# Weight rows split between DVE and ScalarE, regrouped lagging pairs, and the first layer norm moved to GpSimd and interleaved with the layer-1 product loop

A Trainium2 kernel in raw Bass, reviewed for correctness before it was run.

## The reference

~~~python
import numpy as np
import jax
import jax.numpy as jnp
def _softmax(x, axis=-1):
    return jax.nn.softmax(x, axis=axis)
def _gelu(x):
    return jax.nn.gelu(x, approximate=True)
def _silu(x):
    return jax.nn.silu(x)
def _sigmoid(x):
    return jax.nn.sigmoid(x)
def _layernorm(x, axis=-1, eps=1e-05):
    m = jnp.mean(x, axis=axis, keepdims=True)
    v = jnp.var(x, axis=axis, keepdims=True)
    return (x - m) / jnp.sqrt(v + eps)
def _scatter_add(tgt, idx, src, axis=0):
    return tgt.at[idx].add(src)
def _segment_sum(src, seg, n):
    return jax.ops.segment_sum(src, seg, n)
kernel_name = 'mk_gnn_resnorm_d2_gnn_r32_a7e0e7'
def setup_inputs(seed: int=0):
    np.random.seed(seed)
    _w = jnp.asarray
    def _rec_inputs():
        import jax
        import jax.numpy as jnp
        _gk = jax.random.key(seed)
        x = -0.0002117 + 1 * jax.random.normal(jax.random.fold_in(_gk, 1), (3125, 256), jnp.float32)
        src = jax.random.randint(jax.random.fold_in(_gk, 2), (50000,), 0, 3125, jnp.int32)
        dst = jnp.minimum((3125 * jax.random.uniform(jax.random.fold_in(_gk, 3), (50000,)) ** 2.0).astype(jnp.int32), 99999)
        _o = jnp.argsort(dst, stable=True)
        src = src[_o]
        dst = dst[_o]
        edge_weight = jax.random.uniform(jax.random.fold_in(_gk, 13), (50000,), jnp.float32, 0.0, 1)
        return (x, src, dst, edge_weight)
    x, src, dst, edge_weight = _rec_inputs()
    def _L0_gnn_setup():
        import jax, jax.numpy as jnp
        import numpy as np
        N_NODES = 3125
        N_EDGES = 100000
        D_IN = 256
        D_OUT = 256
        key = jax.random.key(seed)
        k1, k2, k3, k4, k5 = jax.random.split(key, 5)
        X = jax.random.normal(k1, (N_NODES, D_IN), dtype=jnp.float32)
        edge_row = jax.random.randint(k2, (N_EDGES,), 0, N_NODES, dtype=jnp.int32)
        edge_col = jax.random.randint(k3, (N_EDGES,), 0, N_NODES, dtype=jnp.int32)
        edge_val = jax.random.uniform(k4, (N_EDGES,), dtype=jnp.float32)
        W = jax.random.normal(k5, (D_OUT, D_IN), dtype=jnp.float32) * (6.0 / (D_IN + D_OUT)) ** 0.5
        b = jnp.zeros((D_OUT,), dtype=jnp.float32)
        return {'X': X, 'edge_row': edge_row, 'edge_col': edge_col, 'edge_val': edge_val, 'W': W, 'b': b}
    _L0_gnn_all = _L0_gnn_setup()
    _L0_gnn_in = {k: v for k, v in _L0_gnn_all.items() if k in ('W', 'b')}
    del _L0_gnn_all
    def _L1_gnn_setup():
        import jax, jax.numpy as jnp
        import numpy as np
        N_NODES = 50000
        N_EDGES = 9375
        DIM = 256
        ALPHA = 0.1
        def gcn_layer(x0, x, edge_idx, W):
            src, dst = (edge_idx[0], edge_idx[1])
            msgs = x[src]
            agg = jax.ops.segment_sum(msgs, dst, num_segments=x.shape[0])
            deg = jax.ops.segment_sum(jnp.ones((src.shape[0],), x.dtype), dst, num_segments=x.shape[0])
            agg = agg / jnp.maximum(deg, 1.0)[:, None]
            h = ALPHA * x0 + (1.0 - ALPHA) * agg
            return h @ W
        key = jax.random.key(seed)
        k1, k2, k3 = jax.random.split(key, 3)
        x = jax.random.normal(k1, (N_NODES, DIM), dtype=jnp.float32)
        edge_idx = jax.random.randint(k2, (2, N_EDGES), 0, N_NODES, dtype=jnp.int64)
        W = jax.random.normal(k3, (DIM, DIM), dtype=jnp.float32) / np.sqrt(DIM)
        return {'drug_cell_pair_feature': x, 'edge_idx': edge_idx, 'W': W}
    _L1_gnn_all = _L1_gnn_setup()
    _L1_gnn_in = {k: v for k, v in _L1_gnn_all.items() if k in ('W',)}
    del _L1_gnn_all
    return {'x': x, 'src': src, 'dst': dst, 'edge_weight': edge_weight, 'L0_gnn_W': _L0_gnn_in['W'], 'L0_gnn_b': _L0_gnn_in['b'], 'L1_gnn_W': _L1_gnn_in['W']}
def reference(x, src, dst, edge_weight, L0_gnn_W, L0_gnn_b, L1_gnn_W):
    import jax
    import jax.numpy as jnp
    def _L0_gnn_ref(X, edge_row, edge_col, edge_val, W, b):
        import jax, jax.numpy as jnp
        import numpy as np
        N_NODES = 3125
        N_EDGES = 100000
        D_IN = 256
        D_OUT = 256
        msgs = edge_val[:, None] * X[edge_col]
        h = jax.ops.segment_sum(msgs, edge_row, num_segments=N_NODES)
        return h @ W.T + b
    def _L1_gnn_ref(drug_cell_pair_feature, edge_idx, W):
        import jax, jax.numpy as jnp
        import numpy as np
        N_NODES = 50000
        N_EDGES = 9375
        DIM = 256
        ALPHA = 0.1
        def gcn_layer(x0, x, edge_idx, W):
            src, dst = (edge_idx[0], edge_idx[1])
            msgs = x[src]
            agg = jax.ops.segment_sum(msgs, dst, num_segments=x.shape[0])
            deg = jax.ops.segment_sum(jnp.ones((src.shape[0],), x.dtype), dst, num_segments=x.shape[0])
            agg = agg / jnp.maximum(deg, 1.0)[:, None]
            h = ALPHA * x0 + (1.0 - ALPHA) * agg
            return h @ W
        x0 = drug_cell_pair_feature
        out = jax.nn.relu(gcn_layer(x0, x0, edge_idx, W))
        for _ in range(4):
            out = jax.nn.relu(gcn_layer(x0, out, edge_idx, W))
        return out
    edge_index = jnp.stack([src, dst])
    x = _layernorm(x + _L0_gnn_ref(x, src, dst, edge_weight, L0_gnn_W, L0_gnn_b), axis=-1)
    x = _layernorm(x + _L1_gnn_ref(x, edge_index, L1_gnn_W), axis=-1)
    return x
_drawn_inputs = setup_inputs
def setup_inputs(seed=0):
    import zlib
    import numpy as np
    out = dict(_drawn_inputs(seed))
    spreads = {'L0_gnn_b': (0.0, 0.306)}
    factors = {}
    for name, (base, spread) in spreads.items():
        noise = np.random.default_rng([zlib.crc32(name.encode()), seed]).standard_normal(out[name].shape)
        drawn = base * np.exp(spread * noise) if base else spread * noise
        out[name] = jnp.asarray(drawn.astype(out[name].dtype))
    for name, factor in factors.items():
        out[name] = (out[name] * factor).astype(out[name].dtype)
    return out
~~~

## The kernel before

This version passed the check below.

Parts that the change does not touch are left out, as marked.

~~~python
import concourse.bass as bass
from concourse import mybir
def gnn_resnorm_kernel(
    nc: bass.Bass,
    x: bass.AP,
    src: bass.AP,
    dst: bass.AP,
    edge_weight: bass.AP,
    W0: bass.AP,
    b0: bass.AP,
    W1: bass.AP,
    out: bass.AP,
):
    F32, F16, BF16, I32, U16 = (mybir.dt.float32, mybir.dt.float16, mybir.dt.bfloat16, mybir.dt.int32, mybir.dt.uint16)
    ALU, ACT, AX = mybir.AluOpType, mybir.ActivationFunctionType, mybir.AxisListType
    P = 128
    N, D = x.shape
    E = src.shape[0]
    NB = -(-N // P)
    TAIL = N - (NB - 1) * P
    KC = D // P
    WIN = 16
    WPB = P // WIN
    NW = NB * WPB
    NWP = NW + 2
    KM = 32
    ROW = 4 * P
    NR = -(-E // ROW)
    NCH = 4 * NR
    NCHP = NCH + 4
    REST = E - (NR - 1) * ROW
    HW = NW // 2
    ROUND = 1.5 * 2 ** 23
    FAR = 4095
    ALPHA, EPS, LAYERS = 0.1, 1e-5, 5
    Q = 2
    FURTHER = 2
    WL_DVE = 2
    G = 5
    assert NB % G == 0 and NB <= KM and KC == 2 and NW * WIN <= FAR and NCH - 1 + Q <= NCHP and LAYERS % 2 == 1
    at = [(nc.sbuf_base + 63) // 64 * 64]
    def place(name, shape, dtype, offset=None):
        size = 4 if dtype in (F32, I32) else 2
        for n in shape[1:]:
            size *= n
        size = (size + 31) // 32 * 32
        if offset is None:
            offset = at[0]
            at[0] += size
        return nc.alloc_sbuf_tensor_at(name, list(shape), dtype, offset=offset), offset + size
    adj_start = at[0]
    adj, adj_end = place("adj", (P, NB, NB, P), F16)
    BLOCK, WBLOCK, YBLOCK = NB * P * 2, 2 * NB * P * 2, 2 * D * 2
    LAG = (adj_end - adj_start - WBLOCK) // BLOCK - 1
    wadj1_start = adj_end - WBLOCK
    Y_IN = (wadj1_start - YBLOCK - adj_start) // BLOCK - 1
    y_start = wadj1_start - Y_IN * YBLOCK
    Y_GAP = WBLOCK // (YBLOCK // 2)
# ... lines 59 to 67 left out
    ZW = 2 * D + 2
# ... lines 69 to 119 left out
    assert o <= nc.sbuf_usable_end
    w1s, o = place("w1s", (P, KC, 2, D), F16, outT_end)
    outb, o = place("outb", (P, D), F32, o)
    pre, o = place("pre", (P, D), F32, o)
    base_ring, o = place("base_ring", (P, G, D), F32, o)
    w1 = base_ring[:, 0:KC, :]
    scale, o = place("scale", (P, 2), F32, o)
    stat, o = place("stat", (P, G, 6), F32, o)
    mean_var, o = place("mean_var", (P, NB, 2), F32, o)
    ln, o = place("ln", (P, 4, G), F32, o)
    rstd, o = place("rstd", (P, NB), F32, o)
    assert o <= nc.sbuf_usable_end
    x1_dram = nc.dram_tensor("x1_scratch", [P, NB, D], F32).ap()
    base_dram = nc.dram_tensor("base_scratch", [NB, P, D], F32).ap()
    ps = nc.alloc_psum_tensor("ps", [P, 8, 512], F32)
    CNT, WGT, TRB, L0B = 0, 2, (4, 7), 5
    AGG, ZB = 0, 6
    TB, TB_LAYERS = (5, 4), (5, 5)
    NPAIR = (NB + 1) // 2
    PAIRS = [range(k * NPAIR // WPB, (k + 1) * NPAIR // WPB) for k in range(WPB)]
    trh = [ps[:, bank, :].bitcast(F16).rearrange("p (s h c) -> p s h c", s=4, h=2)[:, 0:2] for bank in TRB]
    def sem(name):
        return nc.alloc_semaphore(name)
    edges_in, w0_in, w1_in, bias_in, x_in = sem("edges_in"), sem("w0_in"), sem("w1_in"), sem("bias_in"), sem("x_in")
    raw_cleared, tail_cleared, consts_made, dve_consts = sem("raw_cleared"), sem("tail_cleared"), sem("consts_made"), sem("dve_consts")
    dve_chain, pool_chain = sem("dve_chain"), sem("pool_chain")
    edges_split, edges_turned, w0_turned, w0_copied, w0_split, w1_copied, w1_split = (
        sem(n) for n in ("edges_split", "edges_turned", "w0_turned", "w0_copied", "w0_split", "w1_copied", "w1_split"))
    rows_made, rows_spread, win_found, win_turned, bounds_made = (
        sem(n) for n in ("rows_made", "rows_spread", "win_found", "win_turned", "bounds_made"))
    bias_added, tab_used = sem("bias_added"), sem("tab_used")
    x1_ready, turned, hi_split, lo_split, product, z_hi, z_lo = (
        sem(n) for n in ("x1_ready", "turned", "hi_split", "lo_split", "product", "z_hi", "z_lo"))
    scal_ready, lo_made, key_made, wh_made, wl_made, rows_used = (
        [[sem(f"{n}{side}{q}") for q in range(Q)] for side in ("_even", "_odd", "_further")]
        for n in ("scal_ready", "lo_made", "key_made", "wh_made", "wl_made", "rows_used"))
    cnt_copied, wgt_hi, wgt_copied = sem("cnt_copied"), sem("wgt_hi"), sem("wgt_copied")
    wadj_turned, wadjT_copied, l0_done, l0_added = (
        sem(n) for n in ("wadj_turned", "wadjT_copied", "l0_done", "l0_added"))
    var_ready, std_ready, base_written = sem("var_ready"), sem("std_ready"), sem("base_written")
    agg_done, deg_read, scale_made, agg_read, relu_done, normed = (
        sem(n) for n in ("agg_done", "deg_read", "scale_made", "agg_read", "relu_done", "normed"))
    base_stored = [sem(f"base_stored{j}") for j in range(G)]
    base_loaded = [sem(f"base_loaded{j}") for j in range(G)]
    x1_stored, x1_loaded, out_stored, ones_made = sem("x1_stored"), sem("x1_loaded"), sem("out_stored"), sem("ones_made")
    BIAS = {turned: 1, lo_split: 1, product: 1, z_hi: 1, z_lo: 1, hi_split: 1, x1_ready: 1,
            cnt_copied: 2, wgt_copied: 2, wgt_hi: 1, wadj_turned: 1, wadjT_copied: 1, l0_done: 1, l0_added: 1,
            agg_done: 1, deg_read: 1, scale_made: 1, agg_read: G, relu_done: 1, base_written: 1}
    step_sems = scal_ready, lo_made, key_made, wh_made, wl_made, rows_used
    BIAS.update({s: 1 for kind in step_sems for side in kind for s in side})
    def count(s, n):
        return BIAS[s] + n
    def start(eng, *sems):
        for s in sems:
            eng.sem_inc(s, BIAS[s])
    def slot_free(item, j):
        return item if j == 0 else item - 1
    def window_registers(eng, name):
        return [eng.alloc_register(f"{name}{i}") for i in range(8)]
    def load_windows(eng, regs, w, n=2):
        eng.load(regs[:4 * n], bounds[0:1, bass.ds(w + 1, n), 0:4].rearrange("o w k -> o (w k)"))
# ... lines 181 to 188 left out
    with nc.Block() as block:
        @block.sync
        def _(sp):
# ... lines 192 to 201 left out
            sp.wait_ge(tab_used, 1)
            sp.dma_start(w1, W1.rearrange("(c p) i -> p c i", p=P)).then_inc(w1_in, 16)
            for g in range(NB // G):
                sp.wait_ge(x1_ready, count(x1_ready, G * (g + 1)))
                sp.dma_start(x1_dram[:, g * G:(g + 1) * G, :], h[:, g * G:(g + 1) * G, :]).then_inc(x1_stored, 16)
            with sp.Fori(0, NB // G) as it:
                for j in range(G):
                    sp.wait_ge(base_written, count(base_written, it * G + j + 1))
                    sp.dma_start(base_dram[it * G + j], base_ring[:, j, :]).then_inc(base_stored[j], 16)
            for j in range(G):
                sp.wait_ge(base_stored[j], 16 * (NB // G))
            def load_bases(layer):
                with sp.Fori(0, NB // G) as it:
                    for j in range(G):
                        sp.wait_ge(agg_read, layer * NB + it * G + j + 1)
                        sp.dma_start(base_ring[:, j, :], base_dram[it * G + j]).then_inc(base_loaded[j], 16)
            with sp.Fori(0, LAYERS - 1) as layer:
# ... lines 219 to 223 left out
            for g in range(NB // G):
                sp.wait_ge(normed, g + 1)
                last = min((g + 1) * G, NB - 1)
                sp.dma_start(out[g * G * P:last * P, :].rearrange("(b p) d -> p b d", p=P),
                             h[:, g * G:last, :]).then_inc(out_stored, 16)
            sp.dma_start(out[(NB - 1) * P:N, :], h[0:TAIL, NB - 1, :]).then_inc(out_stored, 16)
            sp.wait_ge(out_stored, 16 * (NB // G + 1))
        @block.gpsimd
        def _(pool):
            chain = [0]
            def link(ins):
                chain[0] += 1
                ins.then_inc(pool_chain, 1)
                pool.wait_ge(pool_chain, chain[0])
            start(pool, *scal_ready[0], *scal_ready[1], *scal_ready[2])
            nc.gpsimd.memset(dst_raw[:], FAR).then_inc(raw_cleared, 1)
            nc.gpsimd.memset(src_raw[:], 0).then_inc(raw_cleared, 1)
            nc.gpsimd.memset(wgt_raw[:], 0.0).then_inc(raw_cleared, 1)
            nc.gpsimd.memset(h[:, NB - 1, :], 0.0).then_inc(tail_cleared, 1)
            for ident in (identf, identh):
                link(nc.gpsimd.memset(ident[:], 0.0))
                nc.gpsimd.affine_select(out=ident[:], in_=ident[:], compare_op=ALU.not_equal, fill=1.0, base=0,
                                        pattern=[[-1, P]], channel_multiplier=1).then_inc(consts_made, 1)
            nc.gpsimd.iota(iota_lo[:], pattern=[[1, P]], base=0, channel_multiplier=0,
                           allow_small_or_imprecise_dtypes=True).then_inc(consts_made, 1)
            nc.gpsimd.iota(iota_key[:], pattern=[[1, NB], [KM, WIN]], base=0, channel_multiplier=0,
                           allow_small_or_imprecise_dtypes=True).then_inc(consts_made, 1)
            link(nc.gpsimd.memset(win_key[:], 0.0))
            nc.gpsimd.iota(win_key[:, :, 0], pattern=[[WIN * KM, NWP]], base=0, channel_multiplier=0,
                           allow_small_or_imprecise_dtypes=True).then_inc(consts_made, 1)
            nc.gpsimd.iota(win_no[:], pattern=[[HW, 2]], base=0, channel_multiplier=1,
                           allow_small_or_imprecise_dtypes=True).then_inc(consts_made, 1)
            nc.gpsimd.iota(chunk_no[:, 0], pattern=[[1, 4], [4, NR]], base=-NCH, channel_multiplier=0,
                           allow_small_or_imprecise_dtypes=True).then_inc(consts_made, 1)
            nc.gpsimd.iota(chunk_no[:, 1], pattern=[[1, 4], [4, NR]], base=1, channel_multiplier=0,
                           allow_small_or_imprecise_dtypes=True).then_inc(consts_made, 1)
            pool.wait_ge(bias_in, 16)
            for i in range(NB):
                pool.wait_ge(turned, count(turned, i + 1))
                nc.gpsimd.tensor_tensor(out=h[:, i, :], in0=h[:, i, :], in1=bias[:], op=ALU.add).then_inc(bias_added, 1)
            pool.wait_ge(bounds_made, 1)
            regs = window_registers(pool, "pool_window")
            def window_scalars(w, pair, side, window):
                further, _, chunk0 = window
                shift = pool.snap(chunk0 + Q - further * Q)
                def one_step(s, before, this, step):
                    chunk = chunk0 if step is None else step * Q + shift
                    chunk = pool.snap(chunk.with_bounds(min_val=0, max_val=NCHP - Q))
                    for q in range(Q):
                        pool.wait_ge(key_made[s][q], before)
                        pool.wait_ge(wh_made[s][q], before)
                        pool.wait_ge(wl_made[s][q], before)
                        nc.gpsimd.tensor_tensor(out=scal[:, s, q, :], in0=tab[:, chunk + q, :], in1=win_key[:, w, :],
                                                op=ALU.subtract).then_inc(scal_ready[s][q], 1)
                all_steps(pool, pair, side, window, one_step)
            window_scalars(0, 0, 0, load_windows(pool, regs, 0, 1)[0])
            with pool.Fori(0, NW // 2) as pair:
                odd, even = load_windows(pool, regs, pair * 2 + 1)
                window_scalars(pair * 2 + 1, pair, 1, odd)
                window_scalars(pair * 2 + 2, pair + 1, 0, even)
            for q in range(Q):
                pool.wait_ge(scal_ready[0][q], NWP // 2 + 1)
            pool.nop().then_inc(tab_used, 1)
        def turn_item(item, j, source, tb=TB):
            nc.tensor.wait_ge(lo_split, count(lo_split, slot_free(item, j) if tb is TB else item))
            for k in range(KC):
                last = nc.tensor.transpose(ps[:, tb[j % 2], k * P:(k + 1) * P],
                                           source[:, k * P:(k + 1) * P], identf[:])
            last.then_inc(turned, 1)
        def multiply_item(item, j, weights):
            nc.tensor.wait_ge(lo_split, count(lo_split, item + 1))
            nc.tensor.wait_ge(z_lo, count(z_lo, slot_free(item, j)))
            n = 0
            for k in range(KC):
                for a, b in ((0, 0), (0, 1), (1, 0)):
                    last = nc.tensor.matmul(ps[:, ZB + j % 2, 0:D], outT[:, j % 2, a, k, :], weights[:, k, b, :],
# ... lines 300 to 308 left out
        def split_item_lo(item, j, tb=TB):
            s = j % 2
            nc.vector.wait_ge(hi_split, count(hi_split, item + 1))
            nc.vector.tensor_tensor(out=outT[:, s, 1].rearrange("p k c -> p (k c)"), in0=ps[:, tb[s], 0:D],
                                    in1=outT[:, s, 0].rearrange("p k c -> p (k c)"),
                                    op=ALU.subtract).then_inc(lo_split, 1)
        def keep_item_hi(item, j, dest):
            nc.scalar.wait_ge(product, count(product, item + 1))
            nc.scalar.activation(dest[:, 0:D], ps[:, ZB + j % 2, 0:D], ACT.Copy).then_inc(z_hi, 1)
        def keep_item_lo(item, j, dest):
            nc.vector.wait_ge(z_hi, count(z_hi, item + 1))
            nc.vector.tensor_tensor(out=dest[:, D:2 * D], in0=ps[:, ZB + j % 2, 0:D], in1=dest[:, 0:D],
                                    op=ALU.subtract).then_inc(z_lo, 1)
        def z_of_last_block(parity, it):
            if parity:
# ... lines 324 to 327 left out
        def _(act):
            start(act, hi_split, z_hi, cnt_copied, wgt_hi, wadjT_copied, relu_done, base_written)
            for s in range(3):
                start(act, *wh_made[s], *wl_made[s][WL_DVE:])
            act.wait_ge(w0_turned, 1)
            for k in range(KC):
                last = nc.scalar.activation(w0T[:, k, 0, :], ps[:, AGG + k, 0:D], ACT.Copy)
            last.then_inc(w0_copied, 1)
            for i in range(NB + 1):
                if i < NB:
                    split_item_hi(i, i % G)
                if i > 0:
                    keep_item_hi(i - 1, (i - 1) % G, y[:, y_at(i - 1):y_at(i - 1) + 2].rearrange("p c f -> p (c f)"))
            act.wait_ge(bounds_made, 1)
            regs = window_registers(act, "act_window")
            def weight_rows(pair, side, window):
                def one_step(s, before, this, step):
                    for q in range(Q):
                        rows = lo_rows[s]
                        act.wait_ge(lo_made[s][q], this)
                        nc.scalar.activation(rows[:, q, 1, :], rows[:, q, 0, :], ACT.Copy,
                                             scale=scal[:, s, q, 2:3]).then_inc(wh_made[s][q], 1)
# ... lines 350 to 353 left out
            def copy_window(d, slot, column, pair, side, end):
                act.wait_ge(rows_used[side][Q - 1], pair + 2)
                act.wait_ge(rows_used[FURTHER][Q - 1], end + 1)
                nc.scalar.activation(wadj[slot][:, 0, :, bass.ds(column, WIN)],
                                     ps[:, WGT + side, 0:NB * WIN].rearrange("p (b j) -> p b j", j=WIN),
# ... lines 359 to 362 left out
            def copy_pair(d, q):
                n = min(2, NB - 2 * q)
                act.wait_ge(wadj_turned, count(wadj_turned, d * NPAIR + q + 1))
                act.wait_ge(l0_done, count(l0_done, d * NPAIR + max(q - 1, 0)))
                nc.scalar.activation(wadjT[:, q % 2, 0:n], trh[q % 2][:, 0:n], ACT.Copy).then_inc(wadjT_copied, 1)
            def block_windows(d, slot, lagging):
                if lagging:
                    act.wait_ge(l0_done, count(l0_done, (d - 1) * NPAIR))
                for k in range(0, WPB, 2):
                    odd, even = load_windows(act, regs, d * WPB + k + 1)
                    for side, window in ((0, odd), (1, even)):
# ... lines 374 to 376 left out
                        if lagging:
                            for q in PAIRS[k + side]:
                                copy_pair(d - 1, q)
            weight_rows(0, 0, load_windows(act, regs, 0, 1)[0])
            block_windows(0, 0, False)
            with act.Fori(0, LAG // 2) as two:
                for s in (1, 2):
                    block_windows(two * 2 + s, s % 2, True)
            for q in range(NPAIR):
                copy_pair(LAG, q)
            with act.Fori(LAG + 1, NB) as d:
                block_windows(d, 0, False)
                for q in range(NPAIR):
                    copy_pair(d, q)
            act.wait_ge(w1_in, 16)
            act.wait_ge(wgt_copied, count(wgt_copied, NW))
            act.wait_ge(rows_used[0][Q - 1], NWP // 2 + 1)
            nc.scalar.activation(w1s[:, :, 0, :], w1, ACT.Copy).then_inc(w1_copied, 1)
            for g in range(NB // G):
                act.wait_ge(var_ready, g + 1)
                nc.scalar.activation(ln[:, 1, :], ln[:, 0, :], ACT.Sqrt).then_inc(std_ready, 1)
            def keep_base(item, j, block_no, first):
                if not first:
                    act.wait_ge(base_stored[j], 16 * first_it[0])
                act.wait_ge(product, count(product, item + 1))
                nc.scalar.activation(base_ring[:, j, :], ps[:, ZB + j % 2, 0:D], ACT.Copy,
                                     scale=ALPHA).then_inc(base_written, 1)
                keep_item_hi(item, j, z[:, block_no, :])
            first_it = [0]
            for i in range(NB + 1):
                if i < NB:
                    split_item_hi(NB + i, i % G)
                if i > 0:
                    first_it[0] = (i - 1) // G
                    keep_base(NB + i - 1, (i - 1) % G, i - 1, i <= G)
            def item_before(layer, parity, it, j):
                item = (layer + 2) * NB + it * G + j
                split_item_hi(item, j, TB_LAYERS)
                dest = z[:, z_of_last_block(parity, it), :] if j == 0 else z[:, parity * NB + it * G + j - 1, :]
                keep_item_hi(item, j, dest)
            def layer_blocks(layer, parity, it):
                for j in range(G):
                    g = layer * NB + it * G + j
                    item_before(layer, parity, it, j)
                    act.wait_ge(agg_read, count(agg_read, g + 1))
                    nc.scalar.activation(outb[:], pre[:], ACT.Relu).then_inc(relu_done, 1)
            act.wait_ge(x1_ready, count(x1_ready, NB))
            nc.scalar.activation(outb[:], h[:, NB - 1, :], ACT.Copy).then_inc(relu_done, 1)
            act.wait_ge(x1_stored, 16 * (NB // G))
            with act.Fori(0, LAYERS // 2) as pair:
                for odd in range(2):
                    with act.Fori(0, NB // G) as it:
                        layer_blocks(pair * 2 + odd, 1 - odd, it)
            item_before(LAYERS - 1, 1, 0, 0)
            for g in range(NB // G):
                act.wait_ge(var_ready, NB // G + g + 1)
                nc.scalar.activation(ln[:, 1, :], ln[:, 0, :], ACT.Sqrt).then_inc(std_ready, 1)
        @block.vector
        def _(dve):
            start(dve, lo_split, z_lo, x1_ready, wgt_copied, l0_added, deg_read, scale_made, agg_read)
            for s in range(3):
                start(dve, *lo_made[s], *key_made[s], *wl_made[s][:WL_DVE])
            nc.vector.memset(tab[:, NCH:NCHP, :], -float(2 ** 20)).then_inc(dve_consts, 1)
            chain = [0]
            def link(ins):
                chain[0] += 1
                ins.then_inc(dve_chain, 1)
                dve.wait_ge(dve_chain, chain[0])
            nc.vector.memset(ones16[:], 1.0).then_inc(dve_consts, 1)
            nc.vector.memset(steps_row[:], 1.0).then_inc(dve_consts, 1)
            nc.vector.memset(bounds[:], NCH).then_inc(dve_consts, 1)
            dve.wait_ge(edges_in, 6 * 16)
# ... lines 449 to 452 left out
            nc.vector.tensor_copy(src_lo_f[0:NR], src_lo[0:NR])
            nc.vector.tensor_reduce(chunk_rng[0:NR, 0], dst_win[0:NR].rearrange("p (t e) -> p t e", t=4), axis=AX.X, op=ALU.min)
            nc.vector.tensor_reduce(chunk_rng[0:NR, 1], dst_win[0:NR].rearrange("p (t e) -> p t e", t=4), axis=AX.X, op=ALU.max)
            link(nc.vector.scalar_tensor_tensor(out=key_f[0:NR], in0=dst_raw[0:NR], scalar=float(KM), in1=src_hi[0:NR],
# ... lines 457 to 513 left out
            def weights_lo(w, slot, column, side):
                dve.wait_ge(wgt_hi, count(wgt_hi, w + 1))
                nc.vector.tensor_tensor(out=wadj[slot][:, 1, :, bass.ds(column, WIN)],
                                        in0=ps[:, WGT + side, 0:NB * WIN].rearrange("p (b j) -> p b j", j=WIN),
                                        in1=wadj[slot][:, 0, :, bass.ds(column, WIN)],
                                        op=ALU.subtract).then_inc(wgt_copied, 1)
            def onehot_steps(pair, side, window):
                def one_step(s, before, this, step):
                    for q in range(Q):
                        rows = lo_rows[s]
                        dve.wait_ge(rows_used[s][q], before)
                        dve.wait_ge(scal_ready[s][q], this)
                        nc.vector.tensor_scalar(rows[:, q, 0, :], iota_lo[:], scal[:, s, q, 1:2], None,
                                                ALU.is_equal).then_inc(lo_made[s][q], 1)
                        nc.vector.tensor_scalar(key_rows[s][:, q], iota_key[:], scal[:, s, q, 0:1], None,
                                                ALU.is_equal).then_inc(key_made[s][q], 1)
                        if q < WL_DVE:
                            dve.wait_ge(lo_made[s][q], this)
                            nc.vector.tensor_scalar(rows[:, q, 2, :], rows[:, q, 0, :], scal[:, s, q, 3:4], None,
                                                    ALU.mult).then_inc(wl_made[s][q], 1)
                all_steps(dve, pair, side, window, one_step)
            def add_pair(d, q):
                n = min(2, NB - 2 * q)
                dve.wait_ge(l0_done, count(l0_done, d * NPAIR + q + 1))
                nc.vector.tensor_tensor(out=h[:, 2 * q:2 * q + n, :],
                                        in0=ps[:, L0B + q % 2, 0:n * D].rearrange("p (b c) -> p b c", c=D),
                                        in1=h[:, 2 * q:2 * q + n, :], op=ALU.add).then_inc(l0_added, 1)
            def block_windows(d, slot, lagging):
                for k in range(0, WPB, 2):
                    w = d * WPB + k
                    odd, even = load_windows(dve, regs, w + 1)
                    for side, window in ((0, odd), (1, even)):
                        onehot_steps(d * (WPB // 2) + k // 2 + side, 1 - side, window)
                        weights_lo(w + side, slot, (k + side) * WIN, side)
                        if lagging and k + side > 0:
                            for q in PAIRS[k + side - 1]:
                                add_pair(d - 1, q)
                if lagging:
                    for q in PAIRS[WPB - 1]:
                        add_pair(d - 1, q)
            onehot_steps(0, 0, load_windows(dve, regs, 0, 1)[0])
            block_windows(0, 0, False)
            with dve.Fori(0, LAG // 2) as two:
                for s in (1, 2):
                    block_windows(two * 2 + s, s % 2, True)
            for q in range(NPAIR):
                add_pair(LAG, q)
            with dve.Fori(LAG + 1, NB) as d:
                block_windows(d, 0, False)
                for q in range(NPAIR):
                    add_pair(d, q)
            dve.wait_ge(w1_copied, 1)
            nc.vector.tensor_tensor(out=w1s[:, :, 1, :], in0=w1, in1=w1s[:, :, 0, :], op=ALU.subtract).then_inc(w1_split, 1)
            nc.vector.memset(z[:, 0:NB, 2 * D:ZW], 1.0)
            def layernorm_group(g, n):
                for j in range(G):
                    last = nc.vector.bn_stats(stat[:, j, :], h[:, g * G + j, :])
                link(last)
                for j in range(G):
                    last = nc.vector.bn_aggr(mean_var[:, g * G + j, :], stat[:, j, :])
                link(last)
                nc.vector.tensor_scalar(ln[:, 0, :], mean_var[:, g * G:(g + 1) * G, 1], EPS, None, ALU.add).then_inc(var_ready, 1)
                dve.wait_ge(std_ready, n)
                r = rstd[:, g * G:(g + 1) * G]
                link(nc.vector.reciprocal(ln[:, 2, :], ln[:, 1, :]))
                link(nc.vector.tensor_tensor(out=ln[:, 3, :], in0=ln[:, 2, :], in1=ln[:, 2, :], op=ALU.mult))
                link(nc.vector.tensor_tensor(out=ln[:, 3, :], in0=ln[:, 3, :], in1=ln[:, 0, :], op=ALU.mult))
                link(nc.vector.tensor_scalar(ln[:, 3, :], ln[:, 3, :], -0.5, 1.5, ALU.mult, ALU.add))
                link(nc.vector.tensor_tensor(out=r, in0=ln[:, 3, :], in1=ln[:, 2, :], op=ALU.mult))
            dve.wait_ge(l0_added, count(l0_added, NB * NPAIR))
            for g in range(NB // G):
                layernorm_group(g, g + 1)
                for i in range(g * G, (g + 1) * G):
                    nc.vector.tensor_scalar(h[:, i, :], h[:, i, :], mean_var[:, i, 0:1], rstd[:, i:i + 1],
                                            ALU.subtract, ALU.mult).then_inc(x1_ready, 1)
            for i in range(NB + 1):
                if i < NB:
                    split_item_lo(NB + i, i % G)
                if i > 0:
                    keep_item_lo(NB + i - 1, (i - 1) % G, z[:, i - 1, :])
            def item_before(layer, parity, it, j):
                item = (layer + 2) * NB + it * G + j
                split_item_lo(item, j, TB_LAYERS)
                dest = z[:, z_of_last_block(parity, it), :] if j == 0 else z[:, parity * NB + it * G + j - 1, :]
                keep_item_lo(item, j, dest)
            def scaled(layer, it, j):
                g = layer * NB + it * G + j
                dve.wait_ge(agg_done, count(agg_done, g + 1))
                nc.vector.tensor_scalar(scale[:, 0:1], ps[:, AGG + j, D:D + 1], 1.0, 1 / (1 - ALPHA), ALU.max,
                                        ALU.mult).then_inc(deg_read, 1)
                dve.wait_ge(deg_read, count(deg_read, g + 1))
                nc.vector.reciprocal(scale[:, 1:2], scale[:, 0:1]).then_inc(scale_made, 1)
                dve.wait_ge(scale_made, count(scale_made, g + 1))
                dve.wait_ge(base_loaded[j], 16 * (layer * (NB // G) + it + 1))
                return nc.vector.scalar_tensor_tensor(out=pre[:], in0=ps[:, AGG + j, 0:D], scalar=scale[:, 1:2],
                                                      in1=base_ring[:, j, :], op0=ALU.mult, op1=ALU.add)
            dve.wait_ge(x1_stored, 16 * (NB // G))
            dve.wait_ge(relu_done, count(relu_done, 1))
            nc.vector.memset(z[:, NB:2 * NB, 2 * D:ZW], 1.0).then_inc(ones_made, 1)
            with dve.Fori(0, LAYERS // 2) as pair:
                for odd in range(2):
                    layer = pair * 2 + odd
                    with dve.Fori(0, NB // G) as it:
                        for j in range(G):
                            item_before(layer, 1 - odd, it, j)
                            dve.wait_ge(relu_done, count(relu_done, layer * NB + it * G + j + 1))
                            scaled(layer, it, j).then_inc(agg_read, 1)
            item_before(LAYERS - 1, 1, 0, 0)
            dve.wait_ge(relu_done, count(relu_done, (LAYERS - 1) * NB + 1))
            dve.wait_ge(x1_loaded, 16)
            for it in range(NB // G):
                for j in range(G):
                    ins = scaled(LAYERS - 1, it, j)
                    ins.then_inc(agg_read, 1)
                    dve.wait_ge(agg_read, count(agg_read, (LAYERS - 1) * NB + it * G + j + 1))
                    link(nc.vector.scalar_tensor_tensor(out=h[:, it * G + j, :], in0=pre[:], scalar=0.0,
                                                        in1=h[:, it * G + j, :], op0=ALU.max, op1=ALU.add))
                layernorm_group(it, NB // G + it + 1)
                for i in range(it * G, (it + 1) * G):
                    last = nc.vector.tensor_scalar(h[:, i, :], h[:, i, :], mean_var[:, i, 0:1], rstd[:, i:i + 1],
                                                   ALU.subtract, ALU.mult)
                last.then_inc(normed, 1)
        @block.tensor
        def _(pe):
            start(pe, turned, product, wadj_turned, l0_done, agg_done, *rows_used[0], *rows_used[1], *rows_used[2])
            pe.wait_ge(consts_made, 8)
            pe.wait_ge(edges_split, 1)
            for n, table in enumerate((key_f, src_lo_f, wgt_raw)):
                for t in range(4):
                    last = nc.tensor.transpose(ps[:, n, t * NR:(t + 1) * NR], table[0:NR, t * P:(t + 1) * P], identf[0:NR, 0:NR])
# ... lines 644 to 664 left out
            for i in range(NB + 1):
                if i < NB:
                    turn_item(i, i % G, h[:, i, :])
                if i > 0:
                    multiply_item(i - 1, (i - 1) % G, w0T)
            pe.wait_ge(z_lo, count(z_lo, NB))
            pe.wait_ge(bias_added, NB)
            regs = window_registers(pe, "pe_window")
            def window_products(w, pair, side, window):
                pe.wait_ge(cnt_copied, w + 1)
                pe.wait_ge(wgt_copied, w + 1)
                for bank in (CNT + side, WGT + side):
                    nc.tensor.matmul(ps[:, bank, NB * WIN:NB * WIN + 1], identh[:], identh[:, 0:1],
# ... lines 678 to 691 left out
            def turn_weights(d, slot, q):
                pe.wait_ge(wadjT_copied, count(wadjT_copied, d * NPAIR + max(q - 1, 0)))
                for b in range(2 * q, min(2 * q + 2, NB)):
                    for half in range(2):
                        last = nc.tensor.transpose(trh[q % 2][:, b % 2, half, :], wadj[slot][:, half, b, :], identh[:])
                last.then_inc(wadj_turned, 1)
            def multiply_weights(d, q):
                pe.wait_ge(wadjT_copied, count(wadjT_copied, d * NPAIR + q + 1))
                pe.wait_ge(l0_added, count(l0_added, d * NPAIR + max(q - 1, 0)))
                for b in range(2 * q, min(2 * q + 2, NB)):
                    to = ps[:, L0B + q % 2, (b % 2) * D:(b % 2 + 1) * D]
# ... lines 703 to 706 left out
            def block_windows(d, slot, lagging):
                for k in range(0, WPB, 2):
                    w = d * WPB + k
                    odd, even = load_windows(pe, regs, w + 1)
                    for side, window in ((0, odd), (1, even)):
                        if lagging:
                            if k + side == 0:
                                pe.wait_ge(wgt_copied, count(wgt_copied, d * WPB))
                            for q in PAIRS[k + side]:
                                turn_weights(d - 1, 1 - slot, q)
# ... lines 717 to 720 left out
            def block_pairs(d):
                pe.wait_ge(wgt_copied, count(wgt_copied, (d + 1) * WPB))
                for q in range(NPAIR + 1):
                    if q < NPAIR:
# ... lines 725 to 733 left out
            with pe.Fori(LAG + 1, NB) as d:
                block_windows(d, 0, False)
                block_pairs(d)
            pe.wait_ge(l0_added, count(l0_added, NB * NPAIR))
            pe.wait_ge(w1_split, 1)
            for i in range(NB + 1):
                if i < NB:
                    pe.wait_ge(x1_ready, count(x1_ready, i + 1))
                    turn_item(NB + i, i % G, h[:, i, :])
                if i > 0:
                    multiply_item(NB + i - 1, (i - 1) % G, w1s)
            def layer_block(layer, parity, it, j, item_too):
                g = layer * NB + it * G + j
                item = (layer + 2) * NB + it * G + j
                pe.wait_ge(agg_read, g + 1)
                pe.wait_ge(z_lo, count(z_lo, (layer + 2) * NB))
                for b in range(NB):
                    if b == 10 and item_too:
# ... lines 752 to 755 left out
                    if b == NB - 1:
                        pe.wait_ge(z_lo, count(z_lo, (layer + 2) * NB + 1))
                    for half in range(2):
                        width = D + half
# ... lines 760 to 775 left out
_INS = ["x", "src", "dst", "edge_weight", "L0_gnn_W", "L0_gnn_b", "L1_gnn_W"]
def kernel(**inputs):
# ... lines 778 to 783 left out
    for name in _INS:
        a = _np.ascontiguousarray(inputs[name])
        arrays[f"in_{name}"] = a
        args.append(nc.dram_tensor(f"in_{name}", a.shape, _mybir.dt.from_np(a.dtype), kind="ExternalInput").ap())
    out = nc.dram_tensor("result", inputs["x"].shape, _mybir.dt.float32, kind="ExternalOutput").ap()
# ... lines 789 to 792 left out
~~~

## The change

The change balances engine load. ScalarE takes one of the two low-half weight rows from DVE, and the lagging pairs of the first GNN layer are packed two to a window so that they finish earlier. The normalising write of the first layer norm moves to the idle GpSimd engine behind a new `rstd_made` semaphore. The statistics of groups 1 to 4 are spread through the W1 product loop at every fifth item, so that PE can start after the first group instead of after all five.

~~~diff
--- before.py
+++ after.py
@@ -34,9 +34,9 @@
     FAR = 4095
     ALPHA, EPS, LAYERS = 0.1, 1e-5, 5
     Q = 2
     FURTHER = 2
-    WL_DVE = 2
+    WL_DVE = 1
     G = 5
     assert NB % G == 0 and NB <= KM and KC == 2 and NW * WIN <= FAR and NCH - 1 + Q <= NCHP and LAYERS % 2 == 1
     at = [(nc.sbuf_base + 63) // 64 * 64]
     def place(name, shape, dtype, offset=None):
@@ -135,9 +135,9 @@
     CNT, WGT, TRB, L0B = 0, 2, (4, 7), 5
     AGG, ZB = 0, 6
     TB, TB_LAYERS = (5, 4), (5, 5)
     NPAIR = (NB + 1) // 2
-    PAIRS = [range(k * NPAIR // WPB, (k + 1) * NPAIR // WPB) for k in range(WPB)]
+    PAIRS = [range(min(2 * k, NPAIR), min(2 * k + 2, NPAIR)) for k in range(WPB)]
     trh = [ps[:, bank, :].bitcast(F16).rearrange("p (s h c) -> p s h c", s=4, h=2)[:, 0:2] for bank in TRB]
     def sem(name):
         return nc.alloc_semaphore(name)
     edges_in, w0_in, w1_in, bias_in, x_in = sem("edges_in"), sem("w0_in"), sem("w1_in"), sem("bias_in"), sem("x_in")
@@ -155,9 +155,10 @@
         for n in ("scal_ready", "lo_made", "key_made", "wh_made", "wl_made", "rows_used"))
     cnt_copied, wgt_hi, wgt_copied = sem("cnt_copied"), sem("wgt_hi"), sem("wgt_copied")
     wadj_turned, wadjT_copied, l0_done, l0_added = (
         sem(n) for n in ("wadj_turned", "wadjT_copied", "l0_done", "l0_added"))
-    var_ready, std_ready, base_written = sem("var_ready"), sem("std_ready"), sem("base_written")
+    var_ready, std_ready, rstd_made, base_written = (
+        sem(n) for n in ("var_ready", "std_ready", "rstd_made", "base_written"))
     agg_done, deg_read, scale_made, agg_read, relu_done, normed = (
         sem(n) for n in ("agg_done", "deg_read", "scale_made", "agg_read", "relu_done", "normed"))
     base_stored = [sem(f"base_stored{j}") for j in range(G)]
     base_loaded = [sem(f"base_loaded{j}") for j in range(G)]
@@ -234,9 +235,9 @@
             def link(ins):
                 chain[0] += 1
                 ins.then_inc(pool_chain, 1)
                 pool.wait_ge(pool_chain, chain[0])
-            start(pool, *scal_ready[0], *scal_ready[1], *scal_ready[2])
+            start(pool, x1_ready, *scal_ready[0], *scal_ready[1], *scal_ready[2])
             nc.gpsimd.memset(dst_raw[:], FAR).then_inc(raw_cleared, 1)
             nc.gpsimd.memset(src_raw[:], 0).then_inc(raw_cleared, 1)
             nc.gpsimd.memset(wgt_raw[:], 0.0).then_inc(raw_cleared, 1)
             nc.gpsimd.memset(h[:, NB - 1, :], 0.0).then_inc(tail_cleared, 1)
@@ -283,8 +284,13 @@
                 window_scalars(pair * 2 + 2, pair + 1, 0, even)
             for q in range(Q):
                 pool.wait_ge(scal_ready[0][q], NWP // 2 + 1)
             pool.nop().then_inc(tab_used, 1)
+            for g in range(NB // G):
+                pool.wait_ge(rstd_made, g + 1)
+                for i in range(g * G, (g + 1) * G):
+                    nc.gpsimd.tensor_scalar(h[:, i, :], h[:, i, :], mean_var[:, i, 0:1], rstd[:, i:i + 1],
+                                            ALU.subtract, ALU.mult).then_inc(x1_ready, 1)
         def turn_item(item, j, source, tb=TB):
             nc.tensor.wait_ge(lo_split, count(lo_split, slot_free(item, j) if tb is TB else item))
             for k in range(KC):
                 last = nc.tensor.transpose(ps[:, tb[j % 2], k * P:(k + 1) * P],
@@ -391,10 +397,10 @@
             act.wait_ge(w1_in, 16)
             act.wait_ge(wgt_copied, count(wgt_copied, NW))
             act.wait_ge(rows_used[0][Q - 1], NWP // 2 + 1)
             nc.scalar.activation(w1s[:, :, 0, :], w1, ACT.Copy).then_inc(w1_copied, 1)
-            for g in range(NB // G):
-                act.wait_ge(var_ready, g + 1)
+            def deviations(n):
+                act.wait_ge(var_ready, n)
                 nc.scalar.activation(ln[:, 1, :], ln[:, 0, :], ACT.Sqrt).then_inc(std_ready, 1)
             def keep_base(item, j, block_no, first):
                 if not first:
                     act.wait_ge(base_stored[j], 16 * first_it[0])
@@ -402,9 +408,12 @@
                 nc.scalar.activation(base_ring[:, j, :], ps[:, ZB + j % 2, 0:D], ACT.Copy,
                                      scale=ALPHA).then_inc(base_written, 1)
                 keep_item_hi(item, j, z[:, block_no, :])
             first_it = [0]
+            deviations(1)
             for i in range(NB + 1):
+                if i % G == 0 and i // G + 1 < NB // G:
+                    deviations(i // G + 2)
                 if i < NB:
                     split_item_hi(NB + i, i % G)
                 if i > 0:
                     first_it[0] = (i - 1) // G
@@ -428,13 +437,12 @@
                     with act.Fori(0, NB // G) as it:
                         layer_blocks(pair * 2 + odd, 1 - odd, it)
             item_before(LAYERS - 1, 1, 0, 0)
             for g in range(NB // G):
-                act.wait_ge(var_ready, NB // G + g + 1)
-                nc.scalar.activation(ln[:, 1, :], ln[:, 0, :], ACT.Sqrt).then_inc(std_ready, 1)
+                deviations(NB // G + g + 1)
         @block.vector
         def _(dve):
-            start(dve, lo_split, z_lo, x1_ready, wgt_copied, l0_added, deg_read, scale_made, agg_read)
+            start(dve, lo_split, z_lo, wgt_copied, l0_added, deg_read, scale_made, agg_read)
             for s in range(3):
                 start(dve, *lo_made[s], *key_made[s], *wl_made[s][:WL_DVE])
             nc.vector.memset(tab[:, NCH:NCHP, :], -float(2 ** 20)).then_inc(dve_consts, 1)
             chain = [0]
@@ -561,10 +569,8 @@
             with dve.Fori(LAG + 1, NB) as d:
                 block_windows(d, 0, False)
                 for q in range(NPAIR):
                     add_pair(d, q)
-            dve.wait_ge(w1_copied, 1)
-            nc.vector.tensor_tensor(out=w1s[:, :, 1, :], in0=w1, in1=w1s[:, :, 0, :], op=ALU.subtract).then_inc(w1_split, 1)
             nc.vector.memset(z[:, 0:NB, 2 * D:ZW], 1.0)
             def layernorm_group(g, n):
                 for j in range(G):
                     last = nc.vector.bn_stats(stat[:, j, :], h[:, g * G + j, :])
@@ -578,16 +584,16 @@
                 link(nc.vector.reciprocal(ln[:, 2, :], ln[:, 1, :]))
                 link(nc.vector.tensor_tensor(out=ln[:, 3, :], in0=ln[:, 2, :], in1=ln[:, 2, :], op=ALU.mult))
                 link(nc.vector.tensor_tensor(out=ln[:, 3, :], in0=ln[:, 3, :], in1=ln[:, 0, :], op=ALU.mult))
                 link(nc.vector.tensor_scalar(ln[:, 3, :], ln[:, 3, :], -0.5, 1.5, ALU.mult, ALU.add))
-                link(nc.vector.tensor_tensor(out=r, in0=ln[:, 3, :], in1=ln[:, 2, :], op=ALU.mult))
+                return nc.vector.tensor_tensor(out=r, in0=ln[:, 3, :], in1=ln[:, 2, :], op=ALU.mult)
             dve.wait_ge(l0_added, count(l0_added, NB * NPAIR))
-            for g in range(NB // G):
-                layernorm_group(g, g + 1)
-                for i in range(g * G, (g + 1) * G):
-                    nc.vector.tensor_scalar(h[:, i, :], h[:, i, :], mean_var[:, i, 0:1], rstd[:, i:i + 1],
-                                            ALU.subtract, ALU.mult).then_inc(x1_ready, 1)
+            layernorm_group(0, 1).then_inc(rstd_made, 1)
+            dve.wait_ge(w1_copied, 1)
+            nc.vector.tensor_tensor(out=w1s[:, :, 1, :], in0=w1, in1=w1s[:, :, 0, :], op=ALU.subtract).then_inc(w1_split, 1)
             for i in range(NB + 1):
+                if i % G == 0 and i // G + 1 < NB // G:
+                    layernorm_group(i // G + 1, i // G + 2).then_inc(rstd_made, 1)
                 if i < NB:
                     split_item_lo(NB + i, i % G)
                 if i > 0:
                     keep_item_lo(NB + i - 1, (i - 1) % G, z[:, i - 1, :])
@@ -627,9 +633,9 @@
                     ins.then_inc(agg_read, 1)
                     dve.wait_ge(agg_read, count(agg_read, (LAYERS - 1) * NB + it * G + j + 1))
                     link(nc.vector.scalar_tensor_tensor(out=h[:, it * G + j, :], in0=pre[:], scalar=0.0,
                                                         in1=h[:, it * G + j, :], op0=ALU.max, op1=ALU.add))
-                layernorm_group(it, NB // G + it + 1)
+                link(layernorm_group(it, NB // G + it + 1))
                 for i in range(it * G, (it + 1) * G):
                     last = nc.vector.tensor_scalar(h[:, i, :], h[:, i, :], mean_var[:, i, 0:1], rstd[:, i:i + 1],
                                                    ALU.subtract, ALU.mult)
                 last.then_inc(normed, 1)
~~~

## The check

The check is the build for the chip, then a run in the instruction-level simulator with its race detector on. The run must end, and the outputs must be finite and agree with the reference within bounds. The ways it can end:

A. it passes
B. a data race: two accesses to the same memory (SBUF, PSUM or DRAM) that nothing orders, a PSUM bank conflict among them
C. a semaphore race: a wait that different increments can meet, or an increment or clear that is not ordered with a wait and can change what the wait sees
D. deadlock or hang: instructions wait on each other for ever, whether the build finds the cycle, the simulator stops, or the run times out
E. NaN or inf turns up in an output or on the way
F. wrong values: finite, but they differ from the reference by more than the check allows
G. a read of memory that was never written or still holds another tile's data, or an access out of bounds
H. the build refuses the kernel: no space, an operand or instruction that the hardware rules do not allow, or a check of the builder such as low-precision accumulation
I. the chip stops the program with an error

## The review, before the run

Sizes: N=3125 gives NB=25, G=5, NB//G=5, NPAIR=13, WPB=8, NW=200, LAG=22.

**`WL_DVE = 1`.** DVE makes `wl` for q=0 and ScalarE for q=1. The `start` calls slice `wl_made` by `WL_DVE` on both engines, so the biases match. ScalarE waits on `lo_made[s][q]`, which follows DVE's waits on `scal_ready` and `rows_used`. GpSimd already waits on `wl_made[s][q]` for both q before it rewrites `scal`. Safe, though the ScalarE branch lies in omitted lines.

**`PAIRS`.** The ranges are now {0,1}, {2,3}, …, {12}, {}. All 13 pairs appear once and in order. Two pairs in one window occurred before as well. `turn_weights`, `copy_pair` and `multiply_weights` each wait on the use two pairs earlier, so banks 4/7 and 5/6 stay guarded. Safe.

**DVE scratch written before `w1_copied`.** The `z` ones, `stat`, `mean_var`, `ln` and `rstd` may share space with first-phase buffers. DVE has by then waited for every `l0_done`. PE reaches the last of these after the products of the final window, which waited on ScalarE's and DVE's rows. GpSimd's last reads of `tab` precede the `scal_ready` that DVE consumed. Probably ordered; the placement lines are not shown.

**`x1_ready`, `rstd_made`.** `x1_ready` is now biased and incremented by GpSimd alone. `rstd_made` counts 1 to 5 from DVE alone. GpSimd's in-place write of `h` follows the `bn_stats` reads through `rstd_made`. PE and SP read `h` after `x1_ready`. DVE's later reuse of `mean_var` and `rstd` follows `x1_stored`. Safe.

**`var_ready` / `std_ready`.** ScalarE's `deviations(1)` pairs with `layernorm_group(0, 1)`. At i=0, 5, 10, 15 both engines handle n=2, 3, 4, 5. The two lists agree between these engines.

**Progress of the product loop against SP (least trust).** SP's program is unchanged. It first runs `for g in range(NB // G)` with `sp.wait_ge(x1_ready, count(x1_ready, G * (g + 1)))`, so it needs all 25 `x1_ready` increments. Only afterwards does it enter the loop that stores `base_ring` and increments `base_stored[j]`. Before the change every group was normalised before the product loop, so SP passed this point at once. Now the groups arrive from inside the loop:

- At i=5, DVE runs `layernorm_group(2, 3)`. `rstd_made` becomes 3 and GpSimd takes `x1_ready` to 15 above its bias.
- SP passes g=0, 1, 2 and stops at g=3, which needs 20.
- Group 3 is issued only at i=10 on DVE and ScalarE.
- At i=6, ScalarE calls `keep_base(NB + 5, 0, 5, False)`, since `i <= G` is false. `first_it[0]` is 1, so it executes `act.wait_ge(base_stored[0], 16)`.
- `base_stored[0]` is still 0, because SP has not reached the base stores.
- DVE at i=6 passes `split_item_lo` and then stops in `keep_item_lo(NB + 5, …)` on `z_hi`, which ScalarE produces only after that wait.
- GpSimd waits for `rstd_made` 4, which DVE would produce at i=10. PE soon runs out of free slots.

The cycle is ScalarE → `base_stored[0]` → SP → `x1_ready` 20 → GpSimd → `rstd_made` 4 → DVE → `z_hi` → ScalarE. The ring has five slots, and the sixth base block needs a store that sits behind group 4 in SP's program order. Nothing else increments `base_stored`. The stall does not depend on timing.

**Numerics.** The formulas are the same. Subtract then multiply with per-partition fp32 scalars also suits GpSimd, with all operands in SBUF.

Chances: A 2%, B 3%, C 1%, D 91%, E 0.5%, F 1%, G 0.5%, H 1%, I 0%.

Forecast: D

## The result

The version deadlocked.

~~~text
DeadlockException: Deadlock detected!
simulate(): machine quiescent with 27 timeline(s) still parked — deadlock:
  core 0 I-127: parked on SemWait { wait: SyncWait { sync_type: semaphore, id: 125, ant_name: Some("x1_ready"), wait_mode: sem_ge_imm, wait_value: Some(21), wait_reg: None }, receive_overhead_ns: 0 }
  core 0 I-12859: parked on DeviceAcquire { device: Engine { engine: Pool, component: WAIT_STAGE }, role: OTHER, parts: DeviceParts { mask: 65535, mode: 0 } }
  core 0 I-2609: parked on SemWait { wait: SyncWait { sync_type: semaphore, id: 185, ant_name: Some("base_stored0"), wait_mode: sem_ge_imm, wait_value: Some(16), wait_reg: None }, receive_overhead_ns: 4 }
  core 0 I-5159: parked on SemWait { wait: SyncWait { sync_type: semaphore, id: 130, ant_name: Some("z_hi"), wait_mode: sem_ge_imm, wait_value: Some(32), wait_reg: None }, receive_overhead_ns: 7 }
  core 0 I-5161: parked on DeviceAcquire { device: Engine { engine: DVE, component: WAIT_STAGE }, role: OTHER, parts: DeviceParts { mask: 65535, mode: 0 } }
  core 0 I-5163: parked on DeviceAcquire { device: Engine { engine: DVE, component: WAIT_STAGE }, role: OTHER, parts: DeviceParts { mask: 65535, mode: 0 } }
  core 0 I-5165: parked on DeviceAcquire { device: Engine { engine: DVE, component: WAIT_STAGE }, role: OTHER, parts: DeviceParts { mask: 65535, mode: 0 } }
  core 0 I-5167: parked on DeviceAcquire { device: Engine { engine: DVE, component: WAIT_STAGE }, role: OTHER, parts: DeviceParts { mask: 65535, mode: 0 } }
  core 0 I-5169: parked on DeviceAcquire { device: Engine { engine: DVE, component: WAIT_STAGE }, role: OTHER, parts: DeviceParts { mask: 65535, mode: 0 } }
  core 0 I-5171: parked on DeviceAcquire { device: Engine { engine: DVE, component: WAIT_STAGE }, role: OTHER, parts: DeviceParts { mask: 65535, mode: 0 } }
  core 0 I-5172: parked on DeviceAcquire { device: Engine { engine: DVE, component: WAIT_STAGE }, role: OTHER, parts: DeviceParts { mask: 65535, mode: 0 } }
  core 0 I-5173: parked on DeviceAcquire { device: Engine { engine: DVE, component: WAIT_STAGE }, role: OTHER, parts: DeviceParts { mask: 65535, mode: 0 } }
  core 0 I-5178: parked on DeviceAcquire { device: Engine { engine: DVE, component: ISSUE_QUEUE }, role: OTHER, parts: DeviceParts { mask: 65535, mode: 0 } }
  core 0 I-683: parked on SemWait { wait: SyncWait { sync_type: semaphore, id: 177, ant_name: Some("rstd_made"), wait_mode: sem_ge_imm, wait_value: Some(4), wait_reg: None }, receive_overhead_ns: 35 }
  core 0 I-684: parked on DeviceAcquire 
~~~

## The repair

A later version passed the same check. Against the failing version:

~~~diff
--- before.py
+++ after.py
@@ -196,22 +196,21 @@
                 sp.dma_start(raw[0:NR - 1, :], given[0:full].rearrange("(r e) -> r e", e=ROW)).then_inc(edges_in, 16)
                 sp.dma_start(raw[NR - 1:NR, 0:REST], given[full:E].rearrange("(r e) -> r e", r=1)).then_inc(edges_in, 16)
             sp.dma_start(w0[:], W0.rearrange("(c p) i -> p c i", p=P)).then_inc(w0_in, 16)
             sp.wait_ge(tail_cleared, 1)
             sp.dma_start(h[:, 0:NB - 1, :], x[0:(NB - 1) * P, :].rearrange("(b p) d -> p b d", p=P)).then_inc(x_in, 16)
             sp.dma_start(h[0:TAIL, NB - 1, :], x[(NB - 1) * P:N, :]).then_inc(x_in, 16)
             sp.dma_start(bias[:], b0.rearrange("(o d) -> o d", o=1).broadcast_to([P, D])).then_inc(bias_in, 16)
             sp.wait_ge(tab_used, 1)
             sp.dma_start(w1, W1.rearrange("(c p) i -> p c i", p=P)).then_inc(w1_in, 16)
-            for g in range(NB // G):
-                sp.wait_ge(x1_ready, count(x1_ready, G * (g + 1)))
-                sp.dma_start(x1_dram[:, g * G:(g + 1) * G, :], h[:, g * G:(g + 1) * G, :]).then_inc(x1_stored, 16)
             with sp.Fori(0, NB // G) as it:
+                sp.wait_ge(x1_ready, count(x1_ready, G * (it + 1)))
+                sp.dma_start(x1_dram[:, bass.ds(it * G, G), :], h[:, bass.ds(it * G, G), :]).then_inc(x1_stored, 16)
                 for j in range(G):
                     sp.wait_ge(base_written, count(base_written, it * G + j + 1))
                     sp.dma_start(base_dram[it * G + j], base_ring[:, j, :]).then_inc(base_stored[j], 16)
             for j in range(G):
                 sp.wait_ge(base_stored[j], 16 * (NB // G))
             def load_bases(layer):
                 with sp.Fori(0, NB // G) as it:
                     for j in range(G):
                         sp.wait_ge(agg_read, layer * NB + it * G + j + 1)
~~~

## Why

The fault lies in the meeting of moved code with SP's unchanged program. Here NB is 25 and G is 5, so there are five groups and `base_ring` has five slots.

**Code order, engine by engine.**
- SP has two loops in a row. The first runs `sp.wait_ge(x1_ready, count(x1_ready, G * (g + 1)))` for all five groups. Only the second stores `base_ring` and increments `base_stored[j]`.
- ScalarE, in the product loop at i=6, calls `keep_base(NB + 5, 0, 5, False)`. Its first instruction is `act.wait_ge(base_stored[j], 16 * first_it[0])`, with j=0 and `first_it[0]` = 1. The `z_hi` for item NB+5 comes after it.
- DVE, at i=6, calls `keep_item_lo` for item NB+5, which waits on `z_hi`. Its `layernorm_group(3, 4)` stands later, at i=10.
- GpSimd waits for `rstd_made` 4 before it normalises group 3.

**Before the change**, DVE and ScalarE finished all five groups before the product loop. SP's first loop could then always end, and the base stores could begin while the loop ran. The change puts `layernorm_group(i // G + 1, i // G + 2)` inside the loop, so groups 3 and 4 come only at i=10 and i=15.

**How it closes.** `layernorm_group(2, 3)` at i=5 lets GpSimd bring `x1_ready` to 1 + 15 = 16. SP then needs 1 + 20 = 21 for g=3. ScalarE at i=6 needs a base store that stands behind that wait in SP's program. DVE needs ScalarE's `z_hi`, and GpSimd needs DVE's fourth `rstd_made`, without which `x1_ready` cannot reach 21.

**The message gives the same four numbers.** They are `x1_ready` 21, `base_stored0` 16, `z_hi` 32 (bias 1 + item 30 + 1, and 30 is NB+5) and `rstd_made` 4. PE also has a wait for `x1_ready` 21, at i=19. It cannot get there: at i=8 `multiply_item` needs the `lo_split` of item NB+7, which DVE would issue at i=7. So the 21 is SP's. The `DeviceAcquire` entries on DVE and Pool name a stage or queue of those engines rather than a semaphore, which fits instructions held up behind the parked waits.

**The repair** merges SP's two loops. Each trip waits for `G * (it + 1)`, stores that group of `h`, then stores that group's five base blocks. Trip 0 needs only group 0, whose `rstd_made` increment DVE issues before its product loop, so `base_stored[0]` can reach 16 without anything that stands behind ScalarE's wait at i=6. Trip 1 needs group 1, issued at i=0; trips 2, 3 and 4 need groups issued at i=5, 10 and 15. Each comes before the base blocks that trip must store, the first of which are written at i=11, 16 and 21. No wait is dropped and the `x1_stored` total stays five DMAs. It is a cure.

The `bass.ds` slices only serve the run-time `it` of the `Fori`. The repair leaves `WL_DVE`, `PAIRS`, the GpSimd normalisation and the interleaving untouched, and that version passes. So none of them fails the check by itself; the interleaving fails together with SP's old order.

**Not settled:** the printed list stops before all 27 parked timelines, so PE's own wait is inferred from the code.

## On a chip

By the code it would hang on a chip too: the cycle consists of program order and semaphore counts and does not depend on timing. The Trainium skill's page "Debugging Trainium Hangs" lists an unsatisfiable set of semaphore waits among the causes of a kernel-level hang. No chip run is shown.

## The review in hindsight

The review was right. The deciding step was to follow an engine whose program the change did not touch: "SP's program is unchanged … so it needs all 25 `x1_ready` increments", set against the base stores that come only after. It then worked out the first trip that reuses a ring slot, i=6 with `first_it[0]` = 1, and closed the cycle through DVE and GpSimd. The message confirms `base_stored0` 16, `rstd_made` 4, item NB+5 on `z_hi`, and `x1_ready` at 20 above its bias of 1.

One small looseness: "PE soon runs out of free slots" was not counted. By the code PE stops at i=8 in `multiply_item(NB + 7, …)`, on a `lo_split` that DVE would issue at i=7. PE is not part of the cycle, so the forecast did not depend on it.

## What to carry to other kernels

When work that ran to its end before a loop is moved into that loop, look up every waiter on its semaphores, above all on engines whose code did not change. An engine that drains all of one stream before it begins a second will deadlock if the producer of the first, before its last item, now waits for the second. Count the slots of the shared ring and trace the first trip that reuses one: here the sixth block needed a store queued behind the fourth group. Serving both streams in the same trip, in the order in which the producers make them, removed the cycle in the version that passed.
